# A change to a kernel

A Trainium2 kernel in raw Bass. Each change is traced through the code before it is run; then its result is given, and at the end why.

## The inputs

From the reference program:

~~~python
kernel_name = 'mk_rec_standalone_d1_rec_r8_c638b6'
~~~

The reference program's inputs, by name, type and shape:

~~~text
r_idx: int32 [2048, 26]
L0_rec_fm_emb: float32 [26, 12500, 16]
L0_rec_dnn_emb: float32 [26, 12500, 16]
L0_rec_lin_w: float32 [26, 12500]
L0_rec_fm_bias: float32 []
L0_rec_W1: float32 [416, 64]
L0_rec_b1: float32 [64]
L0_rec_W2: float32 [64, 32]
L0_rec_b2: float32 [32]
L0_rec_W3: float32 [32, 1]
L0_rec_b3: float32 [1]
L0_rec_Wf: float32 [2, 1]
L0_rec_bf: float32 [1]
~~~

## The kernel

This version passes the check below. Parts that the changes do not touch are left out, as marked.

~~~python
from contextlib import ExitStack
import concourse.bass as bass
from concourse import mybir
P = 128
F32 = mybir.dt.float32
BF16 = mybir.dt.bfloat16
I32 = mybir.dt.int32
U32 = mybir.dt.uint32
ALU = mybir.AluOpType
ACT = mybir.ActivationFunctionType
AX = mybir.AxisListType
def deepfm_kernel(nc, r_idx, rows_dram, fm_bias, W1, b1, W2, b2, W3, b3, Wf, bf, out, V, DIRECT):
    B, F = r_idx.shape
    ROW = rows_dram.shape[1]
    D1, D2 = W2.shape
    E = W1.shape[0] // F
    TILES = B // P
    S = F - DIRECT
    DNN, FM, FM_LIN = slice(0, E), slice(E, 2 * E), slice(E, ROW)
    TERMS = E + 2
    WIDE = D1 + TERMS
    assert ROW == 2 * E + 1
    HT = 2
    NH = TILES // HT
    NG = NH // 2
    SPAN = HT * P
    HCELLS = S * HT
    CELLS = 2 * HCELLS
    TOP = 8
    SLOTS = 3 * TOP
    NS = NG * SLOTS
    COLS = 45
    GSTEP = COLS // NG
    GCOLS = GSTEP + 1
    PACE = 90
    WIN = 6
    REACH = 23
    VALUE_BITS = 14
    KEY = 1 << VALUE_BITS
    HALF_BITS = VALUE_BITS // 2
    HALF = 1 << HALF_BITS
    VALUES = 4
    FIELD_BITS = 5
    FIRST = 2
# ... lines 45 to 47 left out
    def low(c, h):
        return min(max((16 * c - PACE * h) // 4 - 1, 0), S - WIN)
    VISITS = [(c, h) for c in range(COLS) for h in range(NH)
              if c >= -(-PACE * h // 16) - 1 and 16 * c - PACE * h <= 4 * REACH]
    NV = len(VISITS)
    SLOT_OF = [VISITS.index((c, h)) for c in range(COLS) for h in [min(h for d, h in VISITS if d == c)]]
    LOWS = sorted({low(c, h) for c, h in VISITS})
    assert all(GSTEP * (h // 2) <= c < GSTEP * (h // 2) + GCOLS for c, h in VISITS)
    X_ROWS = TERMS + WIN * E
    LAND, X_DNN, X_FM = slice(0, ROW), slice(0, E), slice(E, 2 * E)
    X_SQ, X_SPREAD = ROW, slice(ROW + 1, ROW + 1 + WIN * E)
    TURN = slice(E, E + X_ROWS)
    SLOT = E + X_ROWS
    AT, DIR, DIR_TERMS = slice(0, S), slice(32, 32 + DIRECT * E), slice(32 + DIRECT * E, 32 + DIRECT * E + TERMS)
    DIR_SQ = DIR_TERMS.stop - 1
    D_ROWS = DIR_TERMS.stop
    assert S <= 32 and DIR_TERMS.start % 32 == 0 and D1 % 32 == 0 and D_ROWS <= P and X_ROWS <= P
    LAST_LAND = slice(D1 - E, D1 + E + 1)
    PAIR = 2
    PIECES = [(HT * h, HT) for h in range(NH - 1)] + [(TILES - 2, 1), (TILES - 1, 1)]
    PARTS = PIECES
    EARLY = 4
    spread_tiles = range(HT * EARLY, TILES - 1)
    FETCHES, UNITS, waiting = [], [], []
    for d in range(EARLY):
        FETCHES += [("direct", t, i) for t in range(HT * d, HT * d + HT) for i in range(DIRECT)]
        UNITS += [("direct", d, [])]
    for c in range(COLS):
        FETCHES += [("column", c, 0)]
        waiting += [v for v in range(NV) if VISITS[v][0] == c]
        while len(waiting) >= PAIR or waiting and c == COLS - 1:
            UNITS += [("visits", 0, waiting[:PAIR])]
            waiting = waiting[PAIR:]
        done = len(spread_tiles) * DIRECT * c // COLS
        for j in range(done, len(spread_tiles) * DIRECT * (c + 1) // COLS):
            t = spread_tiles[j // DIRECT]
            FETCHES += [("direct", t, j % DIRECT)]
            UNITS += [("direct", d, []) for d, (first, n) in enumerate(PIECES) if j % DIRECT == DIRECT - 1 and first + n - 1 == t]
    FETCHES += [("direct", TILES - 1, i) for i in range(DIRECT)]
    UNITS += [("direct", len(PIECES) - 1, [])]
    N = len(UNITS)
    halves_of = [[VISITS[v][1] for v in vs] if kind == "visits" else [PIECES[n][0] // HT] for kind, n, vs in UNITS]
    visit_units = [k for k in range(N) if UNITS[k][0] == "visits"]
    OPENS = [min(k for k in range(N) if h in halves_of[k]) for h in range(NH)]
    FINAL = [max(k for k in range(N) if h in halves_of[k]) for h in range(NH - 1)] + [N - 2, N - 1]
    assert sorted(set(FINAL)) == FINAL and UNITS[N - 2][1] == len(PIECES) - 2
    assert all(k + 3 <= N - 2 for k in FINAL[:-2])
    assert all(FINAL[h] < OPENS[h + 4] for h in range(NH - 4))
    AHEAD = 4
    with ExitStack() as ctx:
        def sb(name, shape, dt=F32):
            return ctx.enter_context(nc.sbuf_tensor(name, shape, dt))
        def bank(name):
            return ctx.enter_context(nc.psum_tensor(name, [P, 512], F32))
        def sem(name):
            return ctx.enter_context(nc.semaphore(name))
        ident = sb("ident", [P, P])
        direct_base = sb("direct_base", [P, DIRECT])
        key_base = sb("key_base", [P, CELLS])
        barrier_16 = sb("barrier_16", [P, NH, S, HT], U32)
# ... lines 108 to 148 left out
        slot_i = sb("slot_i", [P, NS], U32)
# ... lines 150 to 158 left out
        carried = sb("carried", [P, NS, VALUES], U32)
# ... lines 160 to 165 left out
        col_of = sb("col_of", [P, NS])
        in_cols = sb("in_cols", [P, NS])
        to_slot = sb("to_slot", [P, NS, P], BF16)
        moved = sb("moved", [P, NS, VALUES * GCOLS], BF16)
# ... lines 170 to 172 left out
        left_i = sb("left_i", [1, 1], I32)
        got = sb("got", [P, NG, VALUES, GCOLS])
# ... lines 175 to 178 left out
        got_field = sb("got_field", [P, COLS])
# ... lines 180 to 183 left out
        to_sample = sb("to_sample", [P, AHEAD, PAIR, SPAN])
        direct = sb("direct", [P, TILES, DIRECT, ROW])
# ... lines 186 to 196 left out
        left_row = sb("left_row", [P, NH, S, HT], U32)
        left_in = sb("left_in", [P, TILES, ROW])
        left_w1 = sb("left_w1", [P, E, D1])
        LEFT_TILES = AHEAD * PAIR * SPAN // (D1 * E)
        left_prod = to_sample[:].rearrange("p a c (n e) -> p (a c n) e", e=E).rearrange("p (t n) e -> p t n e", n=D1)
        left_first = sb("left_first", [P, LEFT_TILES, D1])
        left_squares = sb("left_squares", [P, TILES, E])
        left_square = sb("left_square", [P, TILES])
        left_wide = sb("left_wide", [P, TILES, WIDE])
# ... lines 206 to 209 left out
        sums_banks = [bank(f"sums{g}") for g in range(4)]
        xt = [bank(f"xt{i}") for i in range(2)]
        end_bank = bank("end_bank")
        tables = bank("tables")
        sample_no = tables[:, 0:SPAN]
        last_dnn = tables[0:S, SPAN:SPAN + E]
        field_is = [tables[:, SPAN + E + i * PAIR * WIN:SPAN + E + (i + 1) * PAIR * WIN].rearrange(
            "p (c w) -> p c w", w=WIN) for i in range(AHEAD)]
        after_ps, total_ps, temp_ps, to_col_ps = sums_banks
        left_ps = after_ps
        moved_banks = [*xt, end_bank, temp_ps]
        temp = temp_ps[:, 0:NG * CELLS].rearrange("p (g k) -> p g k", k=CELLS)
        temp_cells = temp_ps[:, 0:NG * CELLS].rearrange("p (h f q) -> p h f q", h=NH, q=HT)
        few = temp_ps[:, NG * CELLS:NG * CELLS + NG]
        to_col = to_col_ps[:, 0:SLOTS * GCOLS].rearrange("p (s c) -> p s c", c=GCOLS)
        h2_ps, logit_ps = end_bank[0:D2, 0:SPAN], end_bank[:, SPAN:SPAN + TILES]
        def sums(h, rows, t, n):
            first = h // 4 * SPAN + t % HT * P
            return sums_banks[h % 4][rows, first:first + n * P]
# ... lines 229 to 235 left out
        ident_made = sem("ident_made")
        later_made = sem("later_made")
        tables_made = sem("tables_made")
        step_done = sem("step_done")
# ... lines 240 to 243 left out
        moves_made = sem("moves_made")
        moved_over = sem("moved_over")
        got_kept = sem("got_kept")
# ... lines 247 to 257 left out
        left_ready = sem("left_ready")
# ... lines 259 to 273 left out
        y_kept = sem("y_kept")
# ... lines 275 to 277 left out
        def _(sp):
            sp.dma_start(idx[:], r_idx.rearrange("(p t) f -> p t f", p=P)).then_inc(idx_loaded, 16)
            sp.dma_start(w1_rows[:], W1[0:S * E, :].rearrange("(f e) n -> f e n", e=E)).then_inc(last_loaded, 16)
            sp.wait_ge(zeros_made, 1)
            last = rows_dram[1:F * V + 1, :].rearrange("(f v) r -> f v r", v=V)[:, V - 1, :]
            sp.dma_start(w1_direct[0:S, LAST_LAND], last[0:S, :]).then_inc(last_loaded, 16)
            sp.dma_start(w1_direct[DIR, 0:D1], W1[S * E:F * E, :]).then_inc(w1_loaded, 16)
            for i, f in enumerate(LOWS):
                sp.dma_start(w1_win[TERMS:X_ROWS, i, 0:D1], W1[f * E:(f + WIN) * E, :]).then_inc(w1_loaded, 16)
            sp.wait_ge(y_kept, len(PARTS))
            sp.dma_start(out.rearrange("(p t) -> p t", p=P), y[:]).then_inc(stored, 16)
            sp.wait_ge(stored, 16)
        @block.gpsimd
        def _(gp):
            nc.gpsimd.iota(direct_base[:], [[V, DIRECT]], base=1 + S * V, channel_multiplier=0,
                           allow_small_or_imprecise_dtypes=True).then_inc(base_made, 1)
            nc.gpsimd.iota(key_base[:], [[KEY, CELLS]], base=1, channel_multiplier=0,
                           allow_small_or_imprecise_dtypes=True).then_inc(base_made, 1)
            nc.gpsimd.memset(ident[:], 0.0).then_inc(ident_made, 1)
            nc.gpsimd.memset(later[:], 1.0).then_inc(later_made, 1)
            gp.wait_ge(later_made, 1)
            nc.gpsimd.affine_select(out=later[:], in_=later[:], compare_op=ALU.is_gt, fill=0.0, base=0,
                                    pattern=[[-1, P]], channel_multiplier=1).then_inc(later_made, 1)
            gp.wait_ge(ident_made, 1)
            nc.gpsimd.affine_select(out=ident[:], in_=ident[:], compare_op=ALU.not_equal, fill=1.0, base=0,
                                    pattern=[[-1, P]], channel_multiplier=1).then_inc(ident_made, 1)
            nc.gpsimd.iota(barrier_16[:], [[PACE, NH], [4, S], [0, HT]], base=15, channel_multiplier=0,
                           allow_small_or_imprecise_dtypes=True).then_inc(tables_made, 1)
            nc.gpsimd.iota(sample_table[:], [[1, SPAN]], base=0, channel_multiplier=0,
                           allow_small_or_imprecise_dtypes=True).then_inc(tables_made, 1)
            nc.gpsimd.iota(own_no[:], [[0, 1]], base=0, channel_multiplier=1).then_inc(tables_made, 1)
            nc.gpsimd.iota(group_low[:].rearrange("p (g s) -> p g s", g=NG), [[-PACE // 2, NG], [0, SLOTS]],
                           base=-1 - 4 * FIRST, channel_multiplier=0, allow_small_or_imprecise_dtypes=True
                           ).then_inc(tables_made, 1)
            nc.gpsimd.iota(group_32[:].rearrange("p (g s) -> p g s", g=NG), [[2 << FIELD_BITS, NG], [0, SLOTS]], base=0,
                           channel_multiplier=0, allow_small_or_imprecise_dtypes=True).then_inc(tables_made, 1)
            def fetch(rows, numbers, semaphore):
                nc.gpsimd.indirect_dma_start(out=rows, out_offset=None, in_=rows_dram,
                                             in_offset=bass.IndirectOffsetOnAxis(ap=numbers, axis=0)
                                             ).then_inc(semaphore, 16)
# ... lines 318 to 340 left out
        def _(dve):
            steps = [0]
            def step(ins):
                ins.then_inc(step_done, 1)
                steps[0] += 1
            def settle():
                dve.wait_ge(step_done, steps[0])
            left_steps = [0]
            def left_step(ins):
                ins.then_inc(left_stepped, 1)
                left_steps[0] += 1
            def left_settle():
                dve.wait_ge(left_stepped, left_steps[0])
            def make_direct(ts):
                step(nc.vector.tensor_scalar(direct_wrap[:, ts], idx[:, ts, S:F], 0.0, float(V), ALU.is_lt, ALU.mult))
                settle()
                step(nc.vector.scalar_tensor_tensor(out=direct_value[:, ts], in0=idx[:, ts, S:F], scalar=float(V - 1),
                                                    in1=direct_wrap[:, ts], op0=ALU.min, op1=ALU.add))
                settle()
                n = ts.stop - ts.start
                nc.vector.scalar_tensor_tensor(
                    out=direct_row[:, ts], in0=direct_value[:, ts], scalar=0.0,
                    in1=direct_base[:].unsqueeze(1).broadcast_to([P, n, DIRECT]),
                    op0=ALU.max, op1=ALU.add).then_inc(direct_made, 1)
            def by_cell(t):
                return t[:].rearrange("p (g d) f q -> p g (d f q)", d=2)
            def over_groups(table):
                return table.unsqueeze(1).broadcast_to([P, NG, CELLS])
            def over_halves(table):
                return table[:].rearrange("p f q -> p (f q)").unsqueeze(1).broadcast_to([P, NH, HCELLS])
            def by_half(t):
                return t[:].rearrange("p g (d k) -> p (g d) k", d=2)
# ... lines 373 to 485 left out
            settle()
            nc.vector.tensor_tensor(left_over[:], own_total[:], placed_total[:], ALU.subtract).then_inc(left_made, 1)
            def make_moves(g):
                mine = slice(g * SLOTS, (g + 1) * SLOTS)
                if g:
                    dve.wait_ge(moves_made, 2 * g)
                numbers = sample_no[:, FIRST + GSTEP * g:FIRST + GSTEP * g + GCOLS]
                step(nc.vector.tensor_tensor(to_col, col_of[:, mine].unsqueeze(2).broadcast_to([P, SLOTS, GCOLS]),
                                             numbers.unsqueeze(1).broadcast_to([P, SLOTS, GCOLS]), ALU.is_equal))
                nc.vector.tensor_tensor(to_slot[:, mine, :], slot_i[:, mine].unsqueeze(2).broadcast_to([P, SLOTS, P]),
                                        sample_no[:, 0:P].unsqueeze(1).broadcast_to([P, SLOTS, P]), ALU.is_equal
                                        ).then_inc(moves_made, 1)
                settle()
                nc.vector.tensor_tensor(
                    moved[:, mine, :].rearrange("p s (v c) -> p s v c", c=GCOLS),
                    to_col.unsqueeze(2).broadcast_to([P, SLOTS, VALUES, GCOLS]),
                    carried[:, mine, :].unsqueeze(3).broadcast_to([P, SLOTS, VALUES, GCOLS]), ALU.mult
                ).then_inc(moves_made, 1)
            def decode(g):
                dve.wait_ge(moved_over, g + 1)
                nc.vector.tensor_copy(got[:, g], moved_banks[g][:, 0:VALUES * GCOLS].rearrange(
                    "p (v c) -> p v c", c=GCOLS)).then_inc(got_kept, 1)
                dve.wait_ge(got_kept, g + 1)
                if g:
                    step(nc.vector.tensor_tensor(got[:, g, :, 0], got[:, g, :, 0], got[:, g - 1, :, GSTEP], ALU.add))
                    settle()
                n = GSTEP if g < NG - 1 else GCOLS
                cols = slice(GSTEP * g, GSTEP * g + n)
                step(nc.vector.tensor_copy(got_place[:, cols], got[:, g, 3, 0:n]))
                step(nc.vector.scalar_tensor_tensor(out=got_value[:, cols], in0=got[:, g, 0, 0:n], scalar=float(HALF),
                                                    in1=got[:, g, 1, 0:n], op0=ALU.mult, op1=ALU.add))
                settle()
                step(nc.vector.tensor_scalar(got_field_i[:, cols], got_place[:, cols], (1 << FIELD_BITS) - 1, None,
                                             ALU.bitwise_and))
                step(nc.vector.tensor_scalar(got_half_i[:, cols], got_place[:, cols], FIELD_BITS, None,
                                             ALU.logical_shift_right))
                settle()
                nc.vector.scalar_tensor_tensor(out=pool_row[:, cols], in0=got_field_i[:, cols], scalar=float(V),
                                               in1=got_value[:, cols], op0=ALU.mult, op1=ALU.add).then_inc(pool_made, 1)
                step(nc.vector.scalar_tensor_tensor(out=sample[:, cols], in0=got_half_i[:, cols], scalar=float(SPAN),
                                                    in1=got[:, g, 2, 0:n], op0=ALU.mult, op1=ALU.add))
                step(nc.vector.tensor_copy(got_field[:, cols], got_field_i[:, cols]))
            make_moves(0)
            dve.wait_ge(left_summed, 1)
            nc.vector.tensor_copy(left_i[:], left_ps[0:1, 0:1]).then_inc(left_known, 1)
            for g in range(1, NG):
                make_moves(g)
                decode(g - 1)
            step(nc.vector.tensor_scalar(direct_wide[:, :, AT].rearrange("p (h q) f -> p h f q", q=HT), value[:],
                                         float(V - 1), None, ALU.is_ge))
            decode(NG - 1)
            dve.wait_ge(last_loaded, 32)
            dve.wait_ge(ident_made, 2)
            step(nc.vector.tensor_copy(last_dnn, w1_direct[0:S, D1 - E:D1]))
            step(nc.vector.tensor_tensor(last_squares[:], w1_direct[0:S, D1:D1 + E], w1_direct[0:S, D1:D1 + E], ALU.mult))
# ... lines 541 to 546 left out
            settle()
            nc.vector.tensor_reduce(w1_direct[0:S, 0:D1], last_prod[:], AX.X, ALU.add).then_inc(weights_made, 1)
            nc.vector.tensor_reduce(w1_direct[0:S, WIDE - 1:WIDE], last_squares[:], AX.X, ALU.add
                                    ).then_inc(weights_made, 1)
            def add_left():
                left_step(nc.vector.tensor_scalar(left_place[:], places[:], float(P - 1), None, ALU.add))
                left_settle()
                dve.wait_ge(left_tables_made, 2)
                left_step(nc.vector.tensor_scalar(left_col[:], left_place[:], 7, None, ALU.logical_shift_right))
                left_step(nc.vector.tensor_scalar(left_c[:], half_no[:], -PACE / 4, float(-1 - 4 * FIRST), ALU.mult,
                                                  ALU.add))
                left_settle()
                left_step(nc.vector.scalar_tensor_tensor(out=left_low[:], in0=left_col[:], scalar=4.0, in1=left_c[:],
                                                         op0=ALU.mult, op1=ALU.add))
                left_settle()
                left_step(nc.vector.tensor_scalar(left_b[:], left_low[:], 0.0, float(S - WIN), ALU.max, ALU.min))
                left_settle()
                left_step(nc.vector.tensor_tensor(by_half(left_a), over_halves(field_no), by_half(left_b), ALU.subtract))
                left_settle()
                left_step(nc.vector.scalar_tensor_tensor(out=left_b[:], in0=left_a[:], scalar=-1.0, in1=pooled[:],
                                                         op0=ALU.is_gt, op1=ALU.mult))
                left_settle()
                left_step(nc.vector.scalar_tensor_tensor(out=left_c[:], in0=left_a[:], scalar=float(WIN - 1),
                                                         in1=left_b[:], op0=ALU.is_le, op1=ALU.mult))
                left_settle()
                left_step(nc.vector.scalar_tensor_tensor(out=left_a[:], in0=left_low[:], scalar=float(REACH - 1),
                                                         in1=left_c[:], op0=ALU.is_le, op1=ALU.mult))
                left_settle()
                left_step(nc.vector.scalar_tensor_tensor(out=left_b[:], in0=left_col[:], scalar=float(FIRST + COLS - 1),
                                                         in1=left_a[:], op0=ALU.is_le, op1=ALU.mult))
                left_settle()
                left_step(nc.vector.tensor_tensor(left_a[:], own[:], left_b[:], ALU.subtract))
                left_step(nc.vector.scalar_tensor_tensor(
                    out=by_half(left_c), in0=over_halves(field_no), scalar=float(V),
                    in1=value[:].rearrange("p h f q -> p h (f q)"), op0=ALU.mult, op1=ALU.add))
                left_settle()
                nc.vector.scalar_tensor_tensor(out=by_cell(left_row), in0=left_c[:], scalar=1.0, in1=left_a[:],
                                               op0=ALU.add, op1=ALU.mult).then_inc(left_rows_made, 1)
                for f in range(S):
                    dve.wait_ge(left_landed, 16 * TILES * (f + 1))
                    dve.wait_ge(left_w1_loaded, 16 * (f + 1))
                    left_step(nc.vector.tensor_tensor(left_squares[:], left_in[:, :, FM], left_in[:, :, FM], ALU.mult))
                    left_step(nc.vector.tensor_tensor(left_wide[:, :, D1:D1 + E + 1], left_wide[:, :, D1:D1 + E + 1],
                                                      left_in[:, :, FM_LIN], ALU.add))
                    left_settle()
                    left_step(nc.vector.tensor_reduce(left_square[:], left_squares[:], AX.X, ALU.add))
                    left_settle()
                    left_step(nc.vector.tensor_tensor(left_wide[:, :, WIDE - 1], left_wide[:, :, WIDE - 1],
                                                      left_square[:], ALU.add))
                    for t in range(0, TILES, LEFT_TILES):
                        ts = slice(t, t + LEFT_TILES)
                        left_step(nc.vector.tensor_tensor(
                            left_prod,
                            left_w1[:].rearrange("p e n -> p n e").unsqueeze(1).broadcast_to([P, LEFT_TILES, D1, E]),
                            left_in[:, ts, DNN].unsqueeze(2).broadcast_to([P, LEFT_TILES, D1, E]), ALU.mult))
                        left_settle()
                        left_step(nc.vector.tensor_reduce(left_first[:], left_prod, AX.X, ALU.add))
                        left_settle()
                        left_step(nc.vector.tensor_tensor(left_wide[:, ts, 0:D1], left_wide[:, ts, 0:D1], left_first[:],
                                                          ALU.add))
                        left_settle()
                    dve.sem_inc(left_added, 1)
            left = dve.value_load(left_i[0:1, 0:1], min_val=0, max_val=B * S)
            with dve.If(left > 0):
                add_left()
            dve.sem_inc(left_ready, 1)
            def make_ends():
                dve.wait_ge(small_loaded, 16 * 8)
                terms = slice(D1, D1 + TERMS)
                linear, square = ident[terms, WIDE - 2:WIDE - 1], ident[terms, WIDE - 1:WIDE]
                step(nc.vector.tensor_scalar(const_c[:, 0:1], b3_c, wf1_c, bf_c, ALU.mult, ALU.add))
                step(nc.vector.tensor_tensor(fm_ends[terms, 0:1], linear, square, ALU.add))
                step(nc.vector.scalar_tensor_tensor(out=fm_ends[terms, 1:2], in0=square, scalar=-0.5, in1=linear,
                                                    op0=ALU.mult, op1=ALU.add))
                step(nc.vector.tensor_tensor(out_weights[0:D2, :], w3[:], wf1_c[0:D2], ALU.mult))
                settle()
                step(nc.vector.tensor_scalar(fm_scale[terms, 0:1], fm_ends[terms, 0:1], -0.5, 0.5, ALU.mult, ALU.add))
                nc.vector.tensor_scalar(const_c[:, 1:2], fm_bias_c, wf0_c, const_c[:, 0:1], ALU.mult, ALU.add
                                        ).then_inc(const_made, 1)
                settle()
                step(nc.vector.tensor_tensor(fm_scale[terms, 1:2], fm_scale[terms, 0:1], wf0_c[terms], ALU.mult))
                step(nc.vector.tensor_tensor(fm_shift[terms, 0:1], fm_ends[terms, 1:2], wf0_c[terms], ALU.mult))
                settle()
            def match_samples(m):
                visits = UNITS[visit_units[m]][2]
                if m >= AHEAD:
                    dve.wait_ge(turned, visit_units[m - AHEAD] + 1)
                for j, v in enumerate(visits):
                    c, h = VISITS[v]
                    step(nc.vector.tensor_scalar(field_is[m % AHEAD][:, j, :], sample_no[:, 0:WIN], float(low(c, h)),
                                                 got_field[:, c:c + 1], ALU.add, ALU.is_equal))
                    ins = nc.vector.tensor_scalar(to_sample[:, m % AHEAD, j, :], sample_no, float(SPAN * h),
                                                  sample[:, c:c + 1], ALU.add, ALU.is_equal)
                ins.then_inc(sample_made, 1)
# ... lines 641 to 672 left out
            def end_fm(part):
                t, n = PARTS[part]
                h, at, terms = t // HT, slice(t * P, (t + n) * P), slice(D1, D1 + TERMS)
                dve.wait_ge(first_done, FINAL[part] + 1)
                step(nc.vector.tensor_scalar(fm_line[terms, at], sums(h, terms, t, n), fm_scale[terms, 1:2],
                                             fm_shift[terms, 0:1], ALU.mult, ALU.add))
                settle()
                nc.vector.tensor_tensor(ends[D2:D2 + TERMS, at], fm_line[terms, at], sums(h, terms, t, n), ALU.mult
                                        ).then_inc(fm_kept, 1)
            def unit(k):
                kind, n, visits = UNITS[k]
                if kind == "direct":
                    sum_direct(n)
                else:
                    m = visit_units.index(k)
                    spread_fields(m)
                    if m + 2 < len(visit_units):
                        match_samples(m + 2)
            match_samples(0)
            match_samples(1)
            make_ends()
            for k in range(N - 1):
                unit(k)
                if k - 2 in FINAL:
                    end_fm(FINAL.index(k - 2))
            end_fm(len(PARTS) - 2)
            unit(N - 1)
            end_fm(len(PARTS) - 1)
        @block.tensor
        def _(pe):
            pe.wait_ge(ones_made, 1)
            pe.wait_ge(later_made, 2)
            pe.wait_ge(pooled_made, 1)
            cells = pooled[:].rearrange("p g k -> p (g k)")
            nc.tensor.matmul(after_ps[:, 0:NG * CELLS], lhsT=later[:], rhs=cells, start=True, stop=True
                             ).then_inc(counted, 1)
            nc.tensor.matmul(total_ps[:, 0:NG * CELLS], lhsT=ones_b[:], rhs=cells, start=True, stop=True
                             ).then_inc(counted, 1)
            pe.wait_ge(left_made, 1)
            nc.tensor.matmul(left_ps[0:1, 0:1], lhsT=left_over[:], rhs=ones[:], start=True, stop=True
                             ).then_inc(left_summed, 1)
            for g in range(NG):
                pe.wait_ge(moves_made, 2 * (g + 1))
                for s in range(SLOTS):
                    last = nc.tensor.matmul(moved_banks[g][:, 0:VALUES * GCOLS], lhsT=to_slot[:, g * SLOTS + s, :],
                                            rhs=moved[:, g * SLOTS + s, :], start=s == 0, stop=s == SLOTS - 1)
                last.then_inc(moved_over, 1)
            pe.wait_ge(got_kept, NG)
            pe.wait_ge(ident_made, 2)
            pe.wait_ge(left_ready, 1)
            pe.wait_ge(weights_made, 2)
            pe.wait_ge(w1_loaded, 16 * (1 + len(LOWS)))
            all_rows = slice(0, WIDE)
            def turn(k):
                kind, n, visits = UNITS[k]
                if k >= 2:
                    pe.wait_ge(x_kept, k - 1)
                if kind == "direct":
                    t, tiles = PIECES[n]
                    pe.wait_ge(direct_put, n + 1)
                    pe.wait_ge(direct_summed, n + 1)
                    for j in range(tiles):
                        last = nc.tensor.matmul(xt[k % 2][0:D_ROWS, j * P:(j + 1) * P], lhsT=direct_wide[:, t + j, :],
                                                rhs=ident[:], start=True, stop=True)
                else:
                    m = visit_units.index(k)
                    pe.wait_ge(spread_made, m + 1)
                    pe.wait_ge(squares_made, m + 1)
                    pe.wait_ge(sample_made, m + 1)
                    for j, v in enumerate(visits):
                        last = nc.tensor.matmul(xt[k % 2][0:X_ROWS, j * SPAN:(j + 1) * SPAN], lhsT=pool[:, v, TURN],
                                                rhs=to_sample[:, m % AHEAD, j, :], start=True, stop=True)
                last.then_inc(turned, 1)
            def ready(k, h):
                if h >= 4 and k == OPENS[h]:
                    pe.wait_ge(h1_kept, h - 3)
                    pe.wait_ge(fm_kept, h - 3)
            def add_left(h):
                for t in range(HT * h, HT * (h + 1)):
                    last = nc.tensor.matmul(sums(h, all_rows, t, 1), lhsT=left_wide[:, t, :], rhs=ident[:],
                                            start=False, stop=False)
                return last
            def first(k):
                kind, n, visits = UNITS[k]
                pe.wait_ge(x_kept, k + 1)
                if kind == "direct":
                    t, tiles = PIECES[n]
                    h = t // HT
                    ready(k, h)
                    if n == len(PIECES) - 1:
                        pe.wait_ge(h1_kept, len(PARTS) - 1)
                        pe.wait_ge(fm_kept, len(PARTS) - 1)
                    last = nc.tensor.matmul(sums(h, all_rows, t, tiles), lhsT=w1_direct[:],
                                            rhs=x[k % 2][0:D_ROWS, 0:tiles * P], start=k == OPENS[h],
                                            stop=k == FINAL[n],
                                            skip_group_check=n == len(PIECES) - 1)
                    if k == OPENS[h]:
                        last = add_left(h)
                else:
                    for j, v in enumerate(visits):
                        c, h = VISITS[v]
                        opening = k == OPENS[h] and h not in halves_of[k][:j]
                        if opening:
                            ready(k, h)
                        last = nc.tensor.matmul(sums(h, all_rows, HT * h, HT), lhsT=w1_win[:, LOWS.index(low(c, h)), :],
                                                rhs=x[k % 2][0:X_ROWS, j * SPAN:(j + 1) * SPAN], start=opening,
                                                stop=h < NH - 1 and k == FINAL[h] and h not in halves_of[k][j + 1:])
                        if opening:
                            last = add_left(h)
                last.then_inc(first_done, 1)
            def second(part):
                t, n = PARTS[part]
                pe.wait_ge(h1_kept, part + 1)
                if part:
                    pe.wait_ge(y_kept, part)
                nc.tensor.matmul(h2_ps[:, 0:n * P], lhsT=w2[:], rhs=h1[:, t * P:(t + n) * P], start=True, stop=True
                                 ).then_inc(h2_done, 1)
            def third(part):
                t, n = PARTS[part]
                pe.wait_ge(fm_kept, part + 1)
                pe.wait_ge(h2_kept, part + 1)
                for i in range(t, t + n):
                    last = nc.tensor.matmul(logit_ps[:, i:i + 1], lhsT=ends[:, i * P:(i + 1) * P], rhs=out_weights[:],
                                            start=True, stop=True)
                last.then_inc(logit_done, 1)
            for k in range(N - 1):
                turn(k)
                if k:
                    first(k - 1)
                if k - 2 in FINAL:
# ... lines 803 to 839 left out
            def end_first(part):
                t, n = PARTS[part]
                act.wait_ge(first_done, FINAL[part] + 1)
                nc.scalar.activation(h1[:, t * P:(t + n) * P], sums(t // HT, slice(0, D1), t, n), ACT.Relu,
                                     bias=b1c[:, 0:1]).then_inc(h1_kept, 1)
            def end_second(part):
                t, n = PARTS[part]
                act.wait_ge(h2_done, part + 1)
                nc.scalar.activation(ends[0:D2, t * P:(t + n) * P], h2_ps[:, 0:n * P], ACT.Relu, bias=b2c[:, 0:1]
                                     ).then_inc(h2_kept, 1)
            def end_third(part):
                t, n = PARTS[part]
                act.wait_ge(logit_done, part + 1)
                if part == 0:
                    act.wait_ge(const_made, 1)
                nc.scalar.activation(y[:, t:t + n], logit_ps[:, t:t + n], ACT.Sigmoid, bias=const_c[:, 1:2]
                                     ).then_inc(y_kept, 1)
# ... lines 857 to 871 left out
DIRECT_FIELDS = (1, 20, 21, 22)
_NAMES = ["r_idx", "rows", "fm_bias", "W1", "b1", "W2", "b2", "W3", "b3", "Wf", "bf"]
def kernel(**inputs):
# ... lines 875 to 879 left out
    F, V, E = dnn_emb.shape
# ... lines 881 to 890 left out
    for name in _NAMES:
        a = np.ascontiguousarray(given[name])
        arrays[f"in_{name}"] = a
        args.append(nc.dram_tensor(f"in_{name}", a.shape, mybir.dt.from_np(a.dtype), kind="ExternalInput").ap())
    B = given["r_idx"].shape[0]
    args.append(nc.dram_tensor("out", (B,), F32, kind="ExternalOutput").ap())
# ... lines 897 to 900 left out
~~~

## The check

Each version is built for the chip and then run in the instruction-level simulator with its race detector on. The run must end, and the outputs must be finite and agree with the reference within bounds. A version can fail by a data race, a semaphore race, a deadlock, NaN or inf, wrong values, a read of memory that it has not written, or a refusal by the build. The simulator fills memory that was never written with NaN and refuses most reads of bytes that still belong to an earlier tile. The race detector takes semaphore waits and drains, with what follows from them, as order. Queue order serves between TensorE's matmuls and transposes, except in the row-tile case below; on another engine it does not order a compute instruction's write after an earlier compute instruction's read, whatever the distance. It also counts as data races, when nothing orders them, two engines on one PSUM bank and 32-partition quadrant, reads included; two matmuls from different row tiles of one tiling mode into one bank and quadrant; and two Pool instructions in which different Q7 cores both read or both write the same 16 partitions, the cores being counted from each operand's start partition. A wait on an engine's compute instruction covers its earlier compute instructions. Most reads of SBUF or PSUM bytes last written under another tensor's name are refused, padding included.

## Change 1, to the kernel above

~~~diff
--- before.py
+++ after.py
@@ -68,7 +68,7 @@
     PARTS = PIECES
     EARLY = 4
     spread_tiles = range(HT * EARLY, TILES - 1)
-    FETCHES, UNITS, waiting = [], [], []
+    FETCHES, UNITS, waiting, fetched = [], [], [], []
     for d in range(EARLY):
         FETCHES += [("direct", t, i) for t in range(HT * d, HT * d + HT) for i in range(DIRECT)]
         UNITS += [("direct", d, [])]
@@ -76,23 +76,34 @@
         FETCHES += [("column", c, 0)]
         waiting += [v for v in range(NV) if VISITS[v][0] == c]
         while len(waiting) >= PAIR or waiting and c == COLS - 1:
+            now = {VISITS[v][1] for v in waiting[:PAIR]}
+            UNITS += [("direct", d, []) for d in fetched if PIECES[d][0] // HT in now]
+            fetched = [d for d in fetched if PIECES[d][0] // HT not in now]
             UNITS += [("visits", 0, waiting[:PAIR])]
             waiting = waiting[PAIR:]
         done = len(spread_tiles) * DIRECT * c // COLS
         for j in range(done, len(spread_tiles) * DIRECT * (c + 1) // COLS):
             t = spread_tiles[j // DIRECT]
             FETCHES += [("direct", t, j % DIRECT)]
-            UNITS += [("direct", d, []) for d, (first, n) in enumerate(PIECES) if j % DIRECT == DIRECT - 1 and first + n - 1 == t]
+            fetched += [d for d, (first, n) in enumerate(PIECES) if j % DIRECT == DIRECT - 1 and first + n - 1 == t]
+    UNITS += [("direct", d, []) for d in fetched + [len(PIECES) - 1]]
     FETCHES += [("direct", TILES - 1, i) for i in range(DIRECT)]
-    UNITS += [("direct", len(PIECES) - 1, [])]
     N = len(UNITS)
     halves_of = [[VISITS[v][1] for v in vs] if kind == "visits" else [PIECES[n][0] // HT] for kind, n, vs in UNITS]
     visit_units = [k for k in range(N) if UNITS[k][0] == "visits"]
+    CLOSES = [max(k for k in range(N) if h in halves_of[k]) for h in range(NH)]
     OPENS = [min(k for k in range(N) if h in halves_of[k]) for h in range(NH)]
-    FINAL = [max(k for k in range(N) if h in halves_of[k]) for h in range(NH - 1)] + [N - 2, N - 1]
+    ROUTED = {3: 1, 8: 2, 12: 3}
+    SLOT_PARTS = 2
+    LATE = 4
+    FINAL = []
+    for h in range(NH - 1):
+        FINAL += [max([CLOSES[h]] + [k + 2 for k in FINAL[-1:]] + [max(ROUTED) + 2])]
+    FINAL += [N - 2, N - 1]
     assert sorted(set(FINAL)) == FINAL and UNITS[N - 2][1] == len(PIECES) - 2
     assert all(k + 3 <= N - 2 for k in FINAL[:-2])
-    assert all(FINAL[h] < OPENS[h + 4] for h in range(NH - 4))
+    assert all(FINAL[h] < OPENS[h + 4] for h in range(NH - 4)) and OPENS[LATE] > max(ROUTED) + 2
+    assert sorted(ROUTED.values()) == list(range(1, NG))
     AHEAD = 4
     with ExitStack() as ctx:
         def sb(name, shape, dt=F32):
@@ -101,7 +112,8 @@
             return ctx.enter_context(nc.psum_tensor(name, [P, 512], F32))
         def sem(name):
             return ctx.enter_context(nc.semaphore(name))
-        ident = sb("ident", [P, P])
+        beside_ident = sb("beside_ident", [P, SPAN])
+        ident = beside_ident[:, SPAN - P:SPAN]
         direct_base = sb("direct_base", [P, DIRECT])
         key_base = sb("key_base", [P, CELLS])
         barrier_16 = sb("barrier_16", [P, NH, S, HT], U32)
@@ -197,8 +209,8 @@
         left_row = sb("left_row", [P, NH, S, HT], U32)
         left_in = sb("left_in", [P, TILES, ROW])
         left_w1 = sb("left_w1", [P, E, D1])
-        LEFT_TILES = AHEAD * PAIR * SPAN // (D1 * E)
-        left_prod = to_sample[:].rearrange("p a c (n e) -> p (a c n) e", e=E).rearrange("p (t n) e -> p t n e", n=D1)
+        LEFT_TILES = 2
+        left_prod = sb("left_prod", [P, LEFT_TILES, D1, E])
         left_first = sb("left_first", [P, LEFT_TILES, D1])
         left_squares = sb("left_squares", [P, TILES, E])
         left_square = sb("left_square", [P, TILES])
@@ -215,13 +227,14 @@
         last_dnn = tables[0:S, SPAN:SPAN + E]
         field_is = [tables[:, SPAN + E + i * PAIR * WIN:SPAN + E + (i + 1) * PAIR * WIN].rearrange(
             "p (c w) -> p c w", w=WIN) for i in range(AHEAD)]
-        after_ps, total_ps, temp_ps, to_col_ps = sums_banks
-        left_ps = after_ps
-        moved_banks = [*xt, end_bank, temp_ps]
+        after_ps, total_ps, temp_ps, left_ps = sums_banks
+        moved_ps = end_bank[:, SPAN + TILES:SPAN + TILES + VALUES * GCOLS]
         temp = temp_ps[:, 0:NG * CELLS].rearrange("p (g k) -> p g k", k=CELLS)
         temp_cells = temp_ps[:, 0:NG * CELLS].rearrange("p (h f q) -> p h f q", h=NH, q=HT)
         few = temp_ps[:, NG * CELLS:NG * CELLS + NG]
-        to_col = to_col_ps[:, 0:SLOTS * GCOLS].rearrange("p (s c) -> p s c", c=GCOLS)
+        PART_SLOTS = SLOTS // SLOT_PARTS
+        to_col = tables[:, 512 - PART_SLOTS * GCOLS:512].rearrange("p (s c) -> p s c", c=GCOLS)
+        assert SPAN + E + AHEAD * PAIR * WIN + PART_SLOTS * GCOLS <= 512
         h2_ps, logit_ps = end_bank[0:D2, 0:SPAN], end_bank[:, SPAN:SPAN + TILES]
         def sums(h, rows, t, n):
             first = h // 4 * SPAN + t % HT * P
@@ -293,7 +306,7 @@
                            allow_small_or_imprecise_dtypes=True).then_inc(base_made, 1)
             nc.gpsimd.iota(key_base[:], [[KEY, CELLS]], base=1, channel_multiplier=0,
                            allow_small_or_imprecise_dtypes=True).then_inc(base_made, 1)
-            nc.gpsimd.memset(ident[:], 0.0).then_inc(ident_made, 1)
+            nc.gpsimd.memset(beside_ident[:], 0.0).then_inc(ident_made, 1)
             nc.gpsimd.memset(later[:], 1.0).then_inc(later_made, 1)
             gp.wait_ge(later_made, 1)
             nc.gpsimd.affine_select(out=later[:], in_=later[:], compare_op=ALU.is_gt, fill=0.0, base=0,
@@ -486,25 +499,27 @@
             settle()
             nc.vector.tensor_tensor(left_over[:], own_total[:], placed_total[:], ALU.subtract).then_inc(left_made, 1)
             def make_moves(g):
-                mine = slice(g * SLOTS, (g + 1) * SLOTS)
-                if g:
-                    dve.wait_ge(moves_made, 2 * g)
                 numbers = sample_no[:, FIRST + GSTEP * g:FIRST + GSTEP * g + GCOLS]
-                step(nc.vector.tensor_tensor(to_col, col_of[:, mine].unsqueeze(2).broadcast_to([P, SLOTS, GCOLS]),
-                                             numbers.unsqueeze(1).broadcast_to([P, SLOTS, GCOLS]), ALU.is_equal))
-                nc.vector.tensor_tensor(to_slot[:, mine, :], slot_i[:, mine].unsqueeze(2).broadcast_to([P, SLOTS, P]),
-                                        sample_no[:, 0:P].unsqueeze(1).broadcast_to([P, SLOTS, P]), ALU.is_equal
-                                        ).then_inc(moves_made, 1)
-                settle()
-                nc.vector.tensor_tensor(
-                    moved[:, mine, :].rearrange("p s (v c) -> p s v c", c=GCOLS),
-                    to_col.unsqueeze(2).broadcast_to([P, SLOTS, VALUES, GCOLS]),
-                    carried[:, mine, :].unsqueeze(3).broadcast_to([P, SLOTS, VALUES, GCOLS]), ALU.mult
-                ).then_inc(moves_made, 1)
+                for part in range(SLOT_PARTS):
+                    mine = slice(g * SLOTS + part * PART_SLOTS, g * SLOTS + (part + 1) * PART_SLOTS)
+                    done = SLOT_PARTS * g + part
+                    if done:
+                        dve.wait_ge(moves_made, 2 * done)
+                    step(nc.vector.tensor_tensor(to_col, col_of[:, mine].unsqueeze(2).broadcast_to([P, PART_SLOTS, GCOLS]),
+                                                 numbers.unsqueeze(1).broadcast_to([P, PART_SLOTS, GCOLS]), ALU.is_equal))
+                    nc.vector.tensor_tensor(
+                        to_slot[:, mine, :], slot_i[:, mine].unsqueeze(2).broadcast_to([P, PART_SLOTS, P]),
+                        sample_no[:, 0:P].unsqueeze(1).broadcast_to([P, PART_SLOTS, P]), ALU.is_equal
+                    ).then_inc(moves_made, 1)
+                    settle()
+                    nc.vector.tensor_tensor(
+                        moved[:, mine, :].rearrange("p s (v c) -> p s v c", c=GCOLS),
+                        to_col.unsqueeze(2).broadcast_to([P, PART_SLOTS, VALUES, GCOLS]),
+                        carried[:, mine, :].unsqueeze(3).broadcast_to([P, PART_SLOTS, VALUES, GCOLS]), ALU.mult
+                    ).then_inc(moves_made, 1)
             def decode(g):
                 dve.wait_ge(moved_over, g + 1)
-                nc.vector.tensor_copy(got[:, g], moved_banks[g][:, 0:VALUES * GCOLS].rearrange(
-                    "p (v c) -> p v c", c=GCOLS)).then_inc(got_kept, 1)
+                nc.vector.tensor_copy(got[:, g], moved_ps.rearrange("p (v c) -> p v c", c=GCOLS)).then_inc(got_kept, 1)
                 dve.wait_ge(got_kept, g + 1)
                 if g:
                     step(nc.vector.tensor_tensor(got[:, g, :, 0], got[:, g, :, 0], got[:, g - 1, :, GSTEP], ALU.add))
@@ -525,15 +540,12 @@
                 step(nc.vector.scalar_tensor_tensor(out=sample[:, cols], in0=got_half_i[:, cols], scalar=float(SPAN),
                                                     in1=got[:, g, 2, 0:n], op0=ALU.mult, op1=ALU.add))
                 step(nc.vector.tensor_copy(got_field[:, cols], got_field_i[:, cols]))
+                settle()
             make_moves(0)
             dve.wait_ge(left_summed, 1)
             nc.vector.tensor_copy(left_i[:], left_ps[0:1, 0:1]).then_inc(left_known, 1)
-            for g in range(1, NG):
-                make_moves(g)
-                decode(g - 1)
             step(nc.vector.tensor_scalar(direct_wide[:, :, AT].rearrange("p (h q) f -> p h f q", q=HT), value[:],
                                          float(V - 1), None, ALU.is_ge))
-            decode(NG - 1)
             dve.wait_ge(last_loaded, 32)
             dve.wait_ge(ident_made, 2)
             step(nc.vector.tensor_copy(last_dnn, w1_direct[0:S, D1 - E:D1]))
@@ -596,20 +608,17 @@
                     for t in range(0, TILES, LEFT_TILES):
                         ts = slice(t, t + LEFT_TILES)
                         left_step(nc.vector.tensor_tensor(
-                            left_prod,
+                            left_prod[:],
                             left_w1[:].rearrange("p e n -> p n e").unsqueeze(1).broadcast_to([P, LEFT_TILES, D1, E]),
                             left_in[:, ts, DNN].unsqueeze(2).broadcast_to([P, LEFT_TILES, D1, E]), ALU.mult))
                         left_settle()
-                        left_step(nc.vector.tensor_reduce(left_first[:], left_prod, AX.X, ALU.add))
+                        left_step(nc.vector.tensor_reduce(left_first[:], left_prod[:], AX.X, ALU.add))
                         left_settle()
                         left_step(nc.vector.tensor_tensor(left_wide[:, ts, 0:D1], left_wide[:, ts, 0:D1], left_first[:],
                                                           ALU.add))
                         left_settle()
                     dve.sem_inc(left_added, 1)
-            left = dve.value_load(left_i[0:1, 0:1], min_val=0, max_val=B * S)
-            with dve.If(left > 0):
-                add_left()
-            dve.sem_inc(left_ready, 1)
+            decode(0)
             def make_ends():
                 dve.wait_ge(small_loaded, 16 * 8)
                 terms = slice(D1, D1 + TERMS)
@@ -692,7 +701,16 @@
             match_samples(1)
             make_ends()
             for k in range(N - 1):
+                if k in ROUTED:
+                    make_moves(ROUTED[k])
                 unit(k)
+                if k - 1 in ROUTED:
+                    decode(ROUTED[k - 1])
+                if k - 1 == max(ROUTED):
+                    left = dve.value_load(left_i[0:1, 0:1], min_val=0, max_val=B * S)
+                    with dve.If(left > 0):
+                        add_left()
+                    dve.sem_inc(left_ready, 1)
                 if k - 2 in FINAL:
                     end_fm(FINAL.index(k - 2))
             end_fm(len(PARTS) - 2)
@@ -711,15 +729,15 @@
             pe.wait_ge(left_made, 1)
             nc.tensor.matmul(left_ps[0:1, 0:1], lhsT=left_over[:], rhs=ones[:], start=True, stop=True
                              ).then_inc(left_summed, 1)
-            for g in range(NG):
-                pe.wait_ge(moves_made, 2 * (g + 1))
-                for s in range(SLOTS):
-                    last = nc.tensor.matmul(moved_banks[g][:, 0:VALUES * GCOLS], lhsT=to_slot[:, g * SLOTS + s, :],
-                                            rhs=moved[:, g * SLOTS + s, :], start=s == 0, stop=s == SLOTS - 1)
+            def move(g):
+                for part in range(SLOT_PARTS):
+                    pe.wait_ge(moves_made, 2 * (SLOT_PARTS * g + part + 1))
+                    for i in range(part * PART_SLOTS, (part + 1) * PART_SLOTS):
+                        last = nc.tensor.matmul(moved_ps, lhsT=to_slot[:, g * SLOTS + i, :], rhs=moved[:, g * SLOTS + i, :],
+                                                start=i == 0, stop=i == SLOTS - 1)
                 last.then_inc(moved_over, 1)
-            pe.wait_ge(got_kept, NG)
+            move(0)
             pe.wait_ge(ident_made, 2)
-            pe.wait_ge(left_ready, 1)
             pe.wait_ge(weights_made, 2)
             pe.wait_ge(w1_loaded, 16 * (1 + len(LOWS)))
             all_rows = slice(0, WIDE)
@@ -747,10 +765,13 @@
                 if h >= 4 and k == OPENS[h]:
                     pe.wait_ge(h1_kept, h - 3)
                     pe.wait_ge(fm_kept, h - 3)
-            def add_left(h):
+            def add_left(h, stop):
+                pe.wait_ge(left_ready, 1)
                 for t in range(HT * h, HT * (h + 1)):
-                    last = nc.tensor.matmul(sums(h, all_rows, t, 1), lhsT=left_wide[:, t, :], rhs=ident[:],
-                                            start=False, stop=False)
+                    closing = stop and t == HT * (h + 1) - 1
+                    last = nc.tensor.matmul(sums(h, all_rows, HT * h if closing else t, HT if closing else 1),
+                                            lhsT=left_wide[:, t, :], rhs=beside_ident[:] if closing else ident[:],
+                                            start=False, stop=closing)
                 return last
             def first(k):
                 kind, n, visits = UNITS[k]
@@ -764,10 +785,10 @@
                         pe.wait_ge(fm_kept, len(PARTS) - 1)
                     last = nc.tensor.matmul(sums(h, all_rows, t, tiles), lhsT=w1_direct[:],
                                             rhs=x[k % 2][0:D_ROWS, 0:tiles * P], start=k == OPENS[h],
-                                            stop=k == FINAL[n],
+                                            stop=h >= LATE and (n >= NH - 1 or k == CLOSES[h]),
                                             skip_group_check=n == len(PIECES) - 1)
-                    if k == OPENS[h]:
-                        last = add_left(h)
+                    if k == OPENS[h] and h >= LATE:
+                        last = add_left(h, False)
                 else:
                     for j, v in enumerate(visits):
                         c, h = VISITS[v]
@@ -776,13 +797,16 @@
                             ready(k, h)
                         last = nc.tensor.matmul(sums(h, all_rows, HT * h, HT), lhsT=w1_win[:, LOWS.index(low(c, h)), :],
                                                 rhs=x[k % 2][0:X_ROWS, j * SPAN:(j + 1) * SPAN], start=opening,
-                                                stop=h < NH - 1 and k == FINAL[h] and h not in halves_of[k][j + 1:])
-                        if opening:
-                            last = add_left(h)
+                                                stop=LATE <= h < NH - 1 and k == CLOSES[h] and h not in halves_of[k][j + 1:])
+                        if opening and h >= LATE:
+                            last = add_left(h, False)
+                if k in FINAL[:LATE]:
+                    last = add_left(FINAL.index(k), True)
                 last.then_inc(first_done, 1)
             def second(part):
                 t, n = PARTS[part]
                 pe.wait_ge(h1_kept, part + 1)
+                pe.wait_ge(got_kept, NG)
                 if part:
                     pe.wait_ge(y_kept, part)
                 nc.tensor.matmul(h2_ps[:, 0:n * P], lhsT=w2[:], rhs=h1[:, t * P:(t + n) * P], start=True, stop=True
@@ -796,6 +820,9 @@
                                             start=True, stop=True)
                 last.then_inc(logit_done, 1)
             for k in range(N - 1):
+                if k in ROUTED:
+                    pe.wait_ge(got_kept, ROUTED[k])
+                    move(ROUTED[k])
                 turn(k)
                 if k:
                     first(k - 1)
~~~

### Trace

1. The diff in order.
- Units: direct pieces wait in `fetched`. New `CLOSES`, `ROUTED`, `SLOT_PARTS`, `LATE`, and another `FINAL`.
- `ident` becomes a view of `beside_ident`. `left_prod` gets its own tensor.
- PSUM: `left_ps` is bank 3, `moved_ps` is in `end_bank`, `to_col` is in `tables`.
- Pool: the memset covers `beside_ident`.
- DVE: `make_moves` runs in two parts; `decode` reads `moved_ps` and settles; groups 1 to 3 and the left branch move into the unit loop.
- PE: `move(g)`; the early waits on `got_kept` and `left_ready` are gone; `add_left(h, stop)` comes late for halves 0 to 3; `second` waits for `got_kept`.

2. Constants. `ROUTED.values()` must be 1..NG-1, so NG=4, NH=8, TILES=16. `D_ROWS <= P` and the 32-alignment allow E=16, with D1=64 (old `LEFT_TILES` = 8·256/1024 = 2, equal to the new one). GSTEP=11, GCOLS=12. The 9 pieces are seven pairs, then tiles 14 and 15.

3. Unit list by hand. Visits: h0 columns 0-5, h1 5-11, h2 11-17, h3 16-22, h4 22-28, h5 28-33, h6 33-39, h7 39-44. That is 53 visits in 27 units V0..V26.
- D4 is fetched at c=12 and placed before V13. D5 (c=25) precedes V17. D6 (c=38) precedes V23. D7 and D8 come last.
- k: D0-3 = 0-3, V0-12 = 4-16, D4=17, V13-16 = 18-21, D5=22, V17-22 = 23-28, D6=29, V23-26 = 30-33, D7=34, D8=35; N=36.
- CLOSES = 6, 10, 14, 18, 21, 25, 30, 35. OPENS = 0, 1, 2, 3, 17, 22, 26, 30.
- FINAL = 14, 16, 18, 20, 22, 25, 30, 34, 35.
- Asserts: FINAL is strictly rising; 30+3 <= 34; 14<17, 16<22, 18<26, 20<30; OPENS[4]=17 > 14. All hold.

4. Are columns decoded before `match_samples` reads them? `decode(0)` gives 0..10 before the loop, and `match_samples(0)` and `match_samples(1)`, which follow it, read V0 and V1 (columns 0-3). `decode(1)` follows unit 4 and gives 11..21; V6, the first with column 11, is matched in unit 8. `decode(2)` follows unit 9 and gives 22..32; V13 is matched in unit 15. `decode(3)` follows unit 13. The added `settle()` orders `sample` and `got_field` before those reads.

5. Could the routing cycle lock? PE at k=3 waits `got_kept` 1, from `decode(0)`, which needs only `move(0)`; that needs `moves_made` 4, issued before the weights. Then `move(1)` waits 6 and 8, from `make_moves(1)`, issued by DVE before unit 3. At k=8 `got_kept` 2 comes from `decode(1)` after unit 4; at k=12 the value 3 comes after unit 9. The earliest column fetch needing group 1 is c=11, while units up to 4 use columns 0 and 1. Group 2 begins at column 22, while units to 9 use up to V5, column 10. Group 3 begins at 33, while unit 13 (V9) uses up to 16. No cycle.

6. `moves_made` by hand: part `done` waits 2·done, so g=1 part 0 waits 4 and part 1 waits 6. PE's last wait is 2·(2·3+1+1)=16, and DVE makes 16 increments. `to_col` is written, settled, read into `moved`, and rewritten only after that increment. On the PE side i runs 0..23 with start at 0 only and stop at 23, so the second part accumulates.

7. `tables` layout: 256+16+48=320; `to_col` takes 144 floats, columns 368..511, disjoint from `field_is`. Does another engine touch this bank in the loop? `match_samples` already has DVE writing `field_is` there throughout the loop in the version that passed, so a concurrent ACT reader would already have collided. The DVE operands take one PSUM input each, fp32 output to PSUM: legal.

8. `end_bank`: `moved_ps` is columns 272..319, beside h2 (0..255) and logits (256..271). Its `start=True` clears the whole bank's bits, as the Trainium skill's PSUM page states; would that break h2 or the logits? `second` waits `got_kept` 4, and third follows it, so nothing there is open. DVE's read of group g ends before `move(g+1)`, and the last before ACT or PE uses the bank. No collision.

9. `left_ps` in bank 3: DVE copies it before `weights_made`; PE waits `weights_made` 2 before `first(3)` writes there. Banks 0 to 2 are last read by DVE before that too. Removing the `got_kept` wait loses nothing, as the xt banks no longer hold moves.

10. Late left terms. Halves 0-3 accumulate without stop until `first(FINAL)`: 14, 16, 18, 20. For t=2h+1 the closing matmul writes 256 columns with `beside_ident`: the first 128 columns are zero, the last 128 identity. Tile 2h therefore gains zero and tile 2h+1 its own `left_wide`. t=2h was added just before. Moving size 256 fits. The memset of all 256 columns precedes `ident_made` 2. Does h4's start wipe h0's bits in bank 0? It is at 17, after 14, and `ready` waits h1_kept and fm_kept. For bank 1 it is 22 after 16, bank 2 26 after 18, bank 3 30 after 20.

11. Stops for late halves: h4's at 21, h5's at 25, h6's at 30; D7 and D8 by `n >= 7`. Each group closes before its reader's `first_done` threshold (23, 26, 31, 35, 36).

12. `left_ready` is raised after unit 13; PE waits for it in `first(14)` at k=15. DVE through unit 13 needs turned at most 12 (`match_samples(11)`). No lock. `value_load` of `left_i` follows many settles that cover the copy. With left > 0, does Pool serve the left rows after its fetches? Those lines are left out, so this is not decided. `left_prod` no longer shares `to_sample`, which is live at the branch's new place.

13. Ends: `end_fm(0)` runs after unit 16 and needs first_done 15, given at PE k=15. FINAL gaps are at least 2, so second(1) at k=18 needs y_kept 1. The ACT loop placement is left out; PE has issued turn(18) by then, which lets ACT's keeps up to 18 go on.

14. Space: +8192 bytes for `left_prod` and +512 for `beside_ident` per partition; the total cannot be formed with the declarations left out.

15. Weighing: nothing printed fails. The riskiest new access is `moved_ps` sharing `end_bank` with h2 and the logits, closed by `pe.wait_ge(got_kept, NG)` in `second` and `pe.wait_ge(got_kept, ROUTED[k])` before each move. What remains open is the unseen Pool left branch, ACT's end order and the space. A pass is forecast.

Verdict before the run: it passes the check (chance of passing: 82 in 100).

### Result

The version passed the check.

## Why change 1 passed

A near version failed with a data race:

~~~text
RaceCondition: Single-core race (core 0)
READ(got_field) without proper synchronization with prior op WRITE(got_field) which is DVE instruction #117, but this READ is only synchronized with DVE instructions through #114.
Prior Instruction I-1821 : DVE TensorCopy out=[dt.float32@got_field_set:[[45, 128], [1, 11]]] in=[dt.uint32@got_field_i_set:[[45, 128], [1, 11]]]  update:S[step_done]++1
[cut]
~~~

From that version to this one (the hunks that bear on the fault; 14 others are left out):

~~~diff
--- before.py
+++ after.py
@@ -533,4 +541,5 @@
                                                     in1=got[:, g, 2, 0:n], op0=ALU.mult, op1=ALU.add))
                 step(nc.vector.tensor_copy(got_field[:, cols], got_field_i[:, cols]))
+                settle()
             make_moves(0)
             dve.wait_ge(left_summed, 1)
~~~

The easiest place to break is the hand-over from `decode` to `match_samples`, both on DVE. `decode(g)` ends with `step(nc.vector.tensor_copy(got_field[:, cols], got_field_i[:, cols]))`, and `match_samples` takes `got_field[:, c:c + 1]` as a scalar operand. The added `settle()` at the end of `decode` waits for every counted step, the `sample` and `got_field` writes included.

The near version lacks that line. Its message names the `got_field` TensorCopy, DVE #117, and a read synchronized only through #114. The writer's 11 columns fit any of groups 0 to 2. The reader is likely `match_samples(0)`, which comes soon after `decode(0)` in the version that passed; the reading instruction is cut.

The deciding rule is the check's: only waits and drains order DVE's write and read. The Trainium skill also says that DVE's DRAIN does not make a same-engine read-after-write safe, and gives a `[P,1]` scalar operand read stale on trn2.

In the kernel before the change, the `settle()` before the reduce into `w1_direct`, after `decode(NG - 1)`, covered every group. The change puts `decode(0)` after that `settle()` and the other decodes into the unit loop, which takes all four groups away from that cover. The added line restores it for each group.

The trace in hindsight. Step 4 decided it: it names the added `settle()` as ordering `sample` and `got_field` before their reads, the place where the near version raced. Its column and unit numbers recount correctly.

Step 13 is false: "FINAL gaps are at least 2". FINAL ends 34, 35, a gap of 1.

Step 7 rested partly on the earlier version having passed. Steps 12, 13 and 14 touched left-out lines: Pool's left branch, ACT's order and the space total. D1=64 and E=16 in step 2 were inferred. The pass settles the space, the build and ACT's order in the simulator. It does not show whether the left branch ran.

To carry over. When a producer on DVE is moved next to its consumer on DVE, find the wait that used to cover its last writes and check that one still stands between them, above all for a `[P, 1]` scalar operand.
